# A change to a kernel

A Trainium2 kernel in Tile for eight cores. Each change is traced through the code before it is run; then its result is given, and at the end why.

## The inputs

From the reference program:

~~~python
kernel_name = 'mk_seq_postln_d1_jaxref_r8_abd0ee'
def setup_float32(seed: int=0):
    np.random.seed(seed)
    _w = jnp.asarray
    def _L0_attn_setup():
        import jax, jax.numpy as jnp
        import numpy as np
        MAX_WAVELENGTH = 10000.0
        NEG_INF = -1000000000.0
        def apply_rope(x):
            S, D = (x.shape[1], x.shape[-1])
            inv_freq = 1.0 / MAX_WAVELENGTH ** (jnp.arange(0, D, 2, dtype=jnp.float32) / D)
            t = jnp.arange(S, dtype=jnp.float32)[:, None] * inv_freq[None, :]
            emb = jnp.concatenate([t, t], axis=-1)
            cos = jnp.cos(emb)[None, :, None, :].astype(x.dtype)
            sin = jnp.sin(emb)[None, :, None, :].astype(x.dtype)
            x1, x2 = jnp.split(x, 2, axis=-1)
            rotated = jnp.concatenate([-x2, x1], axis=-1)
            return x * cos + rotated * sin
        key = jax.random.key(0)
        k1, k2, k3 = jax.random.split(key, 3)
        B, S, dim = (2, 256, 128)
        x = jax.random.normal(k1, (B, S, dim), dtype=jnp.float32)
        w_qkv = jax.random.normal(k2, (dim, 3 * dim), dtype=jnp.float32) * dim ** (-0.5)
        w_proj = jax.random.normal(k3, (dim, dim), dtype=jnp.float32) * dim ** (-0.5)
        b_proj = jnp.zeros((dim,), dtype=jnp.float32)
        return {'x': x, 'w_qkv': w_qkv, 'w_proj': w_proj, 'b_proj': b_proj}
    _L0_attn_in = _L0_attn_setup()
    def _L0_ffn_setup():
        import jax, jax.numpy as jnp
        import numpy as np
        N_EMBD = 128
        NUM_EXPERTS = 8
        TOP_K = 2
        D_FF = 4 * N_EMBD
        B, S = (4, 256)
        key = jax.random.key(0)
        ks = jax.random.split(key, 7)
        scale = lambda fan_in: 1.0 / np.sqrt(fan_in)
        x = jax.random.normal(ks[0], (B, S, N_EMBD), dtype=jnp.float32)
        W_router = jax.random.normal(ks[1], (N_EMBD, NUM_EXPERTS), dtype=jnp.float32) * scale(N_EMBD)
        b_router = jnp.zeros((NUM_EXPERTS,), dtype=jnp.float32)
        W1 = jax.random.normal(ks[2], (NUM_EXPERTS, N_EMBD, D_FF), dtype=jnp.float32) * scale(N_EMBD)
        b1 = jnp.zeros((NUM_EXPERTS, D_FF), dtype=jnp.float32)
        W2 = jax.random.normal(ks[3], (NUM_EXPERTS, D_FF, N_EMBD), dtype=jnp.float32) * scale(D_FF)
        b2 = jnpp = jnp.zeros((NUM_EXPERTS, N_EMBD), dtype=jnp.float32)
        return {'x': x, 'W_router': W_router, 'b_router': b_router, 'W1': W1, 'b1': b1, 'W2': W2, 'b2': b2}
    _L0_ffn_in = _L0_ffn_setup()
    _d = {'L0_attn_x': _L0_attn_in['x'], 'L0_attn_w_qkv': _L0_attn_in['w_qkv'], 'L0_attn_w_proj': _L0_attn_in['w_proj'], 'L0_attn_b_proj': _L0_attn_in['b_proj'], 'L0_ffn_W_router': _L0_ffn_in['W_router'], 'L0_ffn_b_router': _L0_ffn_in['b_router'], 'L0_ffn_W1': _L0_ffn_in['W1'], 'L0_ffn_b1': _L0_ffn_in['b1'], 'L0_ffn_W2': _L0_ffn_in['W2'], 'L0_ffn_b2': _L0_ffn_in['b2']}
    _x0 = _d['L0_attn_x']
    _d['L0_attn_x'] = jax.random.normal(jax.random.fold_in(jax.random.key(0), 1), (16, 256, 128), dtype=_x0.dtype)
    del _x0
    return _d
def setup_inputs():
    return {k: jnp.asarray(v).astype(jnp.bfloat16) for k, v in setup_float32(0).items()}
~~~

## The kernel

This version passes the check below.

~~~python
import contextlib
import ml_dtypes
import numpy as np
from concourse import mybir
F32 = mybir.dt.float32
F16 = mybir.dt.float16
BF16 = mybir.dt.bfloat16
ALU = mybir.AluOpType
ACTF = mybir.ActivationFunctionType
P = 128
S = 256
NB = 2
E = 8
FF = 512
SCALE = 8.0 ** -0.5
EPS = 1e-5
BIAS = {}
for _u in range(4):
    BIAS["prep", _u] = -1000 * _u
    BIAS["sc", _u] = -1000 * _u
    BIAS["ch", _u] = 3000 - 1000 * _u
    BIAS["moe", _u] = -8000 - 3000 * _u
BANKS = {"A": [0, 1, 2, 3], "M": [4, 5], "Y": [4, 5], "O": [6], "Z": [7, 6]}
class Buf:
    def __init__(self, cls):
        self.cls, self.bank, self.users, self.left = cls, None, 0, 0
class Op:
    def __init__(self, eng, cost, fn, r, w, bufs, bias):
        self.eng, self.cost, self.fn, self.bufs, self.bias = eng, cost, fn, bufs, bias
        self.r, self.w = r, w
        self.pred, self.succ = [], []
        self.bl = 0.0
class Plan:
    LAT = {("PE", "DVE"): 200, ("PE", "ACT"): 210, ("DVE", "DVE"): 125, ("ACT", "ACT"): 150, ("PE", "PE"): 0, ("POOL", "POOL"): 100}
    def __init__(self, banks, ready):
        self.ops, self.lw, self.lr = [], {}, {}
        self.banks, self.ready = banks, ready
        self.tag, self.bias, self.wait = None, {}, 60.1
        self.extra, self.delta = 256, {}
        self.need, self.phase, self.fill_from = 3300, 8600.0, 600.0
    def op(self, eng, cost, fn, r=(), w=(), bufs=(), bias=0, weight=1.0, lag=0.0):
        if not isinstance(eng, dict):
            eng = {eng: cost}
        if "PE" in eng and isinstance(cost, tuple):
            eng = {"PE": cost[0] * 0.5 + cost[1]}
        tile_cost = cost if isinstance(cost, tuple) else None
        o = Op(eng, min(eng.values()), fn, r, w, bufs, bias)
        o.tag, o.key = self.tag, len(self.ops)
        o.pe, o.weight, o.lag = tile_cost, weight, lag
        pred = {}
        for b in bufs:
            b.users += 1
        o.raw = set()
        for t in r:
            for p in self.lw.get(t, []):
                pred[id(p)] = p
                o.raw.add(id(p))
        for t in w:
            for p in self.lw.get(t, []) + self.lr.get(t, []):
                pred[id(p)] = p
        for t in r:
            self.lr.setdefault(t, []).append(o)
        for t in w:
            self.lw[t], self.lr[t] = [o], []
        pred.pop(id(o), None)
        o.pred = list(pred.values())
        for p in o.pred:
            p.succ.append(o)
        self.ops.append(o)
        return o
    TICK = 3413.3
    def count(self, t, n):
        k = int((t + self.phase) // self.TICK)
        self.cols[k] = self.cols.get(k, 0) + n
    def rate(self, t):
        k = int((t + self.phase) // self.TICK)
        if self.cols.get(k - 1, 0) < self.need:
            return 0.833
        return 0.417 if self.cols.get(k - 2, 0) < self.need else 0.513
    def run(self, t0=0.0):
        self.cols, self.fill_on = {}, True
        for o in reversed(self.ops):
            o.bl = o.cost + max([s.bl + 110 for s in o.succ], default=0.0)
        for o in self.ops:
            o.prio = o.bl + o.bias + self.bias.get(o.tag, 0.0) + self.delta.get(o.key, 0.0)
            for b in o.bufs:
                b.bank, b.left, b.last = None, b.users, None
        eng_t = {}
        bank_t = {b: 0.0 for bs in self.banks.values() for b in bs}
        held = set()
        free = lambda c: [x for x in self.banks[c] if x not in held]
        left = {id(o): len(o.pred) for o in self.ops}
        avail = [o for o in self.ops if not o.pred]
        order = []
        while avail:
            cands = []
            for o in avail:
                need = [b for b in o.bufs if b.bank is None]
                slot, ok = 0.0, True
                per = {}
                for b in need:
                    per[b.cls] = per.get(b.cls, 0) + 1
                for c, n in per.items():
                    fr = free(c)
                    if len(fr) < n:
                        ok = False
                    else:
                        slot = max(slot, sorted(bank_t[x] for x in fr)[n - 1])
                if not ok:
                    continue
                for e, cost in o.eng.items():
                    dep = max([self.ready.get(t, 0.0) for t in o.r] + [slot])
                    for p in o.pred:
                        dep = max(dep, p.end + o.lag + (self.LAT.get((p.on, e), 130) if p.on != e or id(p) in o.raw else 0))
                    for b in o.bufs:
                        if b.last and b.last[0] != e:
                            dep = max(dep, b.last[1] + (200 if b.last[0] == "PE" else 130))
                    st = max(dep, eng_t.get(e, 0.0), t0)
                    if o.pe:
                        cost = (o.pe[0] + (self.extra if self.fill_on and o.weight < 1 else 0)) * self.rate(st) + o.pe[1]
                    cands.append((st, st + cost, e, o))
            if not cands:
                raise RuntimeError("no bank for any ready instruction")
            best = {}
            for c in cands:
                if len(c[3].eng) > 1:
                    alt = min((d for d in cands if d[3] is c[3]), key=lambda d: d[1])
                    if alt[2] != c[2]:
                        continue
                best.setdefault(c[2], []).append(c)
            pick = None
            for e, cs in best.items():
                m = min(c[0] for c in cs)
                prio = lambda c: c[3].prio
                c = max((c for c in cs if c[0] <= m + self.wait), key=prio)
                fill = [d for d in cs if d[1] <= c[0] + 20]
                if fill:
                    c = max(fill, key=prio)
                if pick is None or c[0] < pick[0]:
                    pick = c
            st, en, e, o = pick
            if e == "PE":
                t, o.fill = max(eng_t.get(e, 0.0), self.fill_from), 0
                while self.fill_on and st - t > 70:
                    n = min(256, int((st - t - 40) / self.rate(t)))
                    if n < 32:
                        break
                    self.count(t, n)
                    o.fill += n
                    t += n * self.rate(t)
                if o.pe:
                    self.count(st, o.pe[0] * o.weight)
                o.extra = self.extra if self.fill_on and o.weight < 1 else 0
                self.count(en, o.extra)
            o.on, o.start, o.end = e, st, en
            eng_t[e] = en
            for b in o.bufs:
                b.last = (e, max(en, b.last[1]) if b.last else en)
                if b.bank is None:
                    b.bank = min(free(b.cls), key=lambda x: bank_t[x])
                    held.add(b.bank)
                    if b.bank == 7:
                        self.fill_on = False
                b.left -= 1
                if b.left == 0:
                    held.discard(b.bank)
                    bank_t[b.bank] = en + 130
                else:
                    bank_t[b.bank] = max(bank_t[b.bank], en)
            order.append(o)
            avail.remove(o)
            for sc in o.succ:
                left[id(sc)] -= 1
                if left[id(sc)] == 0:
                    avail.append(sc)
        assert len(order) == len(self.ops)
        return order
    def replay(self, table):
        eng = {"P": "PE", "A": "ACT", "D": "DVE", "G": "POOL"}
        for o in self.ops:
            for b in o.bufs:
                b.bank, b.left = None, b.users
        freed, held, seq = {b: b - 8 for b in range(8)}, set(), 0
        for t in table.split():
            k, *pads = t[1:].split(":")
            o = self.ops[int(k)]
            o.on = eng[t[0]]
            o.fill, o.extra = ([int(p) for p in pads] + [0, 0])[:2]
            for b in o.bufs:
                if b.bank is None:
                    b.bank = min((x for x in self.banks[b.cls] if x not in held), key=freed.get)
                    held.add(b.bank)
                b.left -= 1
                if b.left == 0:
                    held.discard(b.bank)
                    freed[b.bank], seq = seq, seq + 1
            yield o
    def emit(self, dummy, order=None):
        for o in order or self.run():
            if o.on == "PE" and o.fill:
                dummy(o.fill)
            o.fn(o.on)
            if o.on == "PE" and o.extra:
                dummy(o.extra)
ORDER = """
P19:2472 P62 D1 P29 D20 D0 D63 P21 D2 P119 P25 D22 G3 P27 A120 A26 P125 P121 D23 A126 P28 D24 D122 P4 P31 A5 P68 P6:123 A32 D123 P30 D69 P36 D124 A34
P33 P64 D7 D10 D9 A37 P162 D8 P35 D65 P130 A39 P38:214 P129 D11 A163 P136 D13 G12 P40 P127 A137 D14 P128 D41 P131 A139 D66 G222 D42 P168 P164 D67 A134
P43 P140 D169 P138 D44 A132 D165 P135:208 P45 P84 D46 P133 D17 P70 A85 D47 D141 D48 G15 A88 D50 D142 G49 D16 A71 P143:1199 P77 D18 G89 A144 D54 A74
G72 P145:435 D51 P55 D166 G86 P90 A78 P73 D52 D56 P91 D146 G75 A53 D167 P224 G79 P240 A81 D147 P87 D57 P76 D148 D150 P80 A241 G149 D58 P246 D82 D59
A95 P83:131 D247 P243 P242 A92 P232 D244 G96 P249 G93 A233 P235 D154 P245 A250 D236 P226 P229 A227 P251 D151 D230 P248 P60 P94 P97 D252 A61 P184 P225
P155 P177 D98 A185 D152 D156 P237 D99 A153 P228 D186 A178 D157 P100 P234 D101 P231 A181 D158 D179 P102 D159 A188 D238 P304 G182 P191 A305 D103 G189
P183 P239 D104 A195 P253 D105 D107 P190 G106 P170 A192 D254 D196 P306 D255 D108 A171 P197 D256 P180 D111 G193 P187 G257 P315 A174 D109 D172 P112 P194
P301 D113 A110 D258 G175 P173 A316 P160 P264 D114 D161 P267 A302 D115 D265 P261 P259 A268 P176 P275 D116 D198 P270 A262 D276 P117 P281 A118 P303 A271
D199 P260 P284 D219 A282 P200 P269 D220 D285 P272 A201 P266 D221 P202 P263 D203 P278 D273 P318 A279 P321 P298 D204 A319 D205 P274 D207 G206 D322 P283
A299 P277 D211 P280 P286 D208 P212 D209 P300 D287 A213 P312 A210 P296 P297 P307 A223 D214 D313 P288 P320 P323 D215 D289 P317 D216 D290 D308 P314 G291
P341 G292 P344 D324 A342 P309 P338 D293 A345 P335 D310 P355 G294 A339 G295 P217 P346 D218 P352 A336 D356 P311 A353 P325 P349 D326 P340 A350 D327 P358
D328 P337 G329 A359 P343 P357 D347 P354 P360 P351 D370 D330 P371 D361 P333 G331 P334 P348 G332 D372 P362 D363 D364 A365 D366 D367 G368 G369
"""
def input_shard_spec():
    return {"L0_attn_x": (("core_a", "core_b", "hbm"), None, None)}
def _consts():
    inv = 1.0 / 10000.0 ** (np.arange(0, 8, 2, dtype=np.float64) / 8)
    pos = np.arange(S)
    d = np.arange(P) % 8
    ang = pos[None, :] * inv[d % 4][:, None]
    cos = np.cos(ang)
    sin = np.sin(ang) * np.where(d < 4, -1.0, 1.0)[:, None]
    half = np.concatenate([cos, sin], 1).astype(np.float16).view(np.uint16)
    ident = np.zeros((P, 0))
    masks = np.stack([((np.arange(P) % 32) // 8 == i) for i in range(4)], 1).astype(np.float64)
    tie = np.tile(np.arange(E)[None, :] * 2.0 ** -19, (P, 1))
    front = np.concatenate([masks, tie], 1).astype(ml_dtypes.bfloat16).view(np.uint16)
    ident = ident.astype(ml_dtypes.bfloat16).view(np.uint16)
    return np.concatenate([front, half, ident], 1).view(ml_dtypes.bfloat16)
def kernel(tc, ins, outs):
    nc = tc.nc
    x = ins["L0_attn_x"]
    wqkv_d = ins["L0_attn_w_qkv"]
    wproj_d = ins["L0_attn_w_proj"]
    bproj_d = ins["L0_attn_b_proj"]
    wr_d = ins["L0_ffn_W_router"]
    br_d = ins["L0_ffn_b_router"]
    w1_d = ins["L0_ffn_W1"]
    b1_d = ins["L0_ffn_b1"]
    w2_d = ins["L0_ffn_W2"]
    b2_d = ins["L0_ffn_b2"]
    out = outs[0]
    cn = _consts()
    cst_d = nc.inline_tensor(cn, name="cst_tab")
    with tc.sbuf_pool(name="c", bufs=1) as cp, tc.psum_pool(name="ps", bufs=1) as psp:
        warm = cp.tile([P, 256], BF16, name="warm")
        nc.vector.memset(warm[:], 0.0)
        xs = cp.tile([P, 4, P], BF16, name="x_sb")
        xv = x[:, :, :].rearrange("b (q p) d -> b p q d", p=P)
        nc.sync.dma_start(out=xs[:, 0:2], in_=xv[0])
        wqkv = cp.tile([P, 384], BF16, name="wqkv")
        nc.scalar.dma_start(out=wqkv[:], in_=wqkv_d[:, :])
        cw = cn.shape[1]
        cst = cp.tile([P, cw], BF16, name="cst")
        nc.sync.dma_start(out=cst[:], in_=cst_d[:, :])
        masks, tie = cst[:, 0:4], cst[:, 4:12]
        nc.scalar.dma_start(out=xs[:, 2:4], in_=xv[1])
        pwr = cp.tile([P, P + 2 * E], BF16, name="pwr")
        wproj = pwr[:, 0:P]
        nc.sync.dma_start(out=wproj, in_=wproj_d[:, :])
        iwt = cp.tile([P, P + E], BF16, name="iw")
        iw, ident = iwt[:], iwt[:, 0:P]
        nc.scalar.dma_start(out=iwt[:, P:P + E], in_=wr_d[:, :])
        brow = cp.tile([P, P + E], BF16, name="brow")
        nc.vector.memset(iwt[:, 0:P], 1.0)
        nc.gpsimd.affine_select(out=iwt[:, 0:P], in_=iwt[:, 0:P], pattern=[[1, P]], compare_op=ALU.is_equal, fill=0.0, base=0, channel_multiplier=-1)
        res = cp.tile([P, P], BF16, name="res")
        nc.vector.memset(res[:, 0:P - 1], 1.0)
        nc.gpsimd.affine_select(out=res[:, 0:P - 1], in_=res[:, 0:P - 1], pattern=[[1, P - 1]], compare_op=ALU.is_equal, fill=0.0, base=0, channel_multiplier=-1)
        nc.vector.memset(res[:, P - 1:P], -1.0)
        nc.gpsimd.affine_select(out=res[:, P - 1:P], in_=res[:, P - 1:P], pattern=[[0, 1]], compare_op=ALU.is_gt, fill=0.0, base=P - 1, channel_multiplier=-1)
        x1c = cp.tile([P, 4, P], BF16, name="x1c")
        nc.vector.memset(x1c[:, :, P - 1:P], 1.0)
        cmask = cp.tile([P, P], BF16, name="cmask")
        nc.vector.memset(cmask[:], 0.0)
        nc.gpsimd.affine_select(out=cmask[:], in_=cmask[:], pattern=[[1, P]], compare_op=ALU.is_ge, fill=-1e30, base=0, channel_multiplier=-1)
        tri = cp.tile([P, P], BF16, name="tri")
        nc.vector.memset(tri[:], 1.0)
        nc.gpsimd.affine_select(out=tri[:], in_=tri[:], pattern=[[1, P]], compare_op=ALU.is_ge, fill=0.0, base=0, channel_multiplier=-1)
        ones_sq = cp.tile([P, P], BF16, name="ones_sq")
        nc.vector.memset(ones_sq[:], 1.0)
        nc.vector.memset(brow[:], 0.0)
        b2 = cp.tile([P, P], BF16, name="b2")
        nc.vector.memset(b2[:], 0.0)
        wt_all = cp.tile([P, 4, 64, 2], BF16, name="wt_all")
        mhalf = cp.tile([P, 1], F32, name="mhalf")
        nc.gpsimd.memset(mhalf[:], -0.5)
        epst = cp.tile([P, 1], F32, name="epst")
        nc.gpsimd.memset(epst[:], EPS)
        v = [cp.tile([P, 2, 16, 9], BF16, name=f"v_{b}") for b in range(2)]
        for b in range(2):
            nc.vector.memset(v[b][:, :, :, 8:9], 1.0)
        nc.gpsimd.dma_start(out=brow[0:1, 0:P], in_=bproj_d[:].unsqueeze(0))
        bcol = cp.tile([P, 1], BF16, name="bcol")
        nc.gpsimd.dma_start(out=bcol[:], in_=bproj_d[:].unsqueeze(1))
        brb = cp.tile([P, E], BF16, name="brb")
        nc.gpsimd.dma_start(out=brb[:], in_=br_d[:].partition_broadcast(P))
        nc.gpsimd.dma_start(out=b2[0:2 * E:2, :], in_=b2_d[:, :])
        nc.vector.memset(wt_all[:], 0.0)
        w1 = cp.tile([P, E, FF], BF16, name="w1")
        w1r = cp.tile([P, E, FF], BF16, name="w1r")
        w1p = cp.tile([P, E, FF], BF16, name="w1p")
        w2 = cp.tile([P, E, 4, P], BF16, name="w2")
        for h in range(2):
            es = slice(4 * h, 4 * h + 4)
            nc.sync.dma_start(out=w1[:, es], in_=w1_d[es, :, :].rearrange("e d f -> d e f"))
            nc.sync.dma_start(out=w1r[:, es], in_=w1_d[es, P - 1, :].partition_broadcast(P))
        nc.sync.dma_start(out=w1p[P - 1:P, :, :], in_=b1_d[:, :].unsqueeze(0))
        for h in range(2):
            es = slice(4 * h, 4 * h + 4)
            nc.sync.dma_start(out=w2[:, es], in_=w2_d[es, :, :].rearrange("e (f c) d -> f e c d", f=P))
        banks = [psp.tile([P, 512], F32, name=f"bank{i}") for i in range(8)]
        ready = {"cmask": 2900, "tri": 3150, "x0": 2700, "x1": 3800, "wqkv": 2900, "cst": 3500, "wproj": 4200, "wr": 4200, "bcol": 3200, "brow": 9200, "brb": 4000,
                 "b2": 10800, "w1_0": 7600, "w1_1": 10700, "b1r": 10800, "w2_0": 12400, "w2_1": 14000}
        for q in range(4):
            ready[f"ident{q}"] = 2300
        pl = Plan(BANKS, ready)
        cur = [pl]
        def op(*a, **k):
            return cur[0].op(*a, **k)
        V, G, T, S_ = nc.vector, nc.gpsimd, nc.tensor, nc.scalar
        PEMASK = (0, 2)
        SGRP = ((0, 1), (2, 3))
        def f32(buf, shape):
            n = int(np.prod(shape))
            ap = banks[buf.bank][:, 0:n]
            if len(shape) == 1:
                return ap
            if len(shape) == 2:
                return ap.rearrange("p (a b) -> p a b", b=shape[1])
            return ap.rearrange("p (a b c) -> p a b c", b=shape[1], c=shape[2])
        def b16(buf, shape):
            n = int(np.prod(shape))
            ap = banks[buf.bank][:].bitcast(BF16)[:, 0:n]
            if len(shape) == 1:
                return ap
            return ap.rearrange("p (a b) -> p a b", b=shape[1])
        def copy(e, out, in_):
            if e == "ACT":
                S_.copy(out=out, in_=in_)
            else:
                (V if e == "DVE" else G).tensor_copy(out=out, in_=in_)
        tiles = {}
        def st_(n, shape, dt=F32):
            if n not in tiles:
                tiles[n] = cp.tile([P] + shape, dt, name=n)
            return tiles[n]
        wrot = cp.tile([P, 32, 2, 4], BF16, name="wrot")
        wq4 = wqkv[:, 0:256].rearrange("p (h t f) -> p h t f", t=2, f=4)
        wrotf = wrot[:].rearrange("p h t f -> p (h t f)")
        mask2 = cp.tile([P, 4, 2], F16, name="mask2")
        for t in range(2):
            op("DVE", 102, lambda e, t=t: V.tensor_copy(out=wrot[:, :, t, :], in_=wq4[:, :, 1 - t, :]), r=["wqkv"], w=[f"wrot{t}"])
        op("DVE", 73, lambda e: V.tensor_copy(out=mask2[:], in_=masks.unsqueeze(2).to_broadcast([P, 4, 2])), r=["cst"], w=["mask2"])
        bB = st_("bB", [E])
        csum = st_("csum", [E])
        wpT = cp.tile([P, P], BF16, name="wpT")
        op({"POOL": 150, "DVE": 75}, 0, lambda e: (V if e == "DVE" else G).tensor_tensor(out=bB[:], in0=brb[:], in1=tie, op=ALU.subtract), r=["brb", "cst"], w=["bB"])
        tb, sb = Buf("M"), Buf("M")
        op("PE", (P, 0), lambda e: T.transpose(b16(tb, [P]), wproj, ident), r=["wproj"], w=["tpw"], bufs=[tb])
        op("ACT", 158, lambda e: S_.copy(out=wpT[:], in_=b16(tb, [P])), r=["tpw"], w=["wpT"], bufs=[tb])
        def router_mm(e):
            ps = f32(sb, [4, E])
            T.matmul(ps[:, 0], lhsT=wpT[:], rhs=iwt[:, P:P + E], start=True, stop=True)
            T.matmul(ps[:, 1], lhsT=ones_sq[:], rhs=iwt[:, P:P + E], start=True, stop=True)
            T.matmul(ps[0:1, 2], lhsT=bcol[:], rhs=iwt[:, P:P + E], start=True, stop=True)
        op("PE", 170, router_mm, r=["wpT", "wr", "bcol"], w=["psw"], bufs=[sb])
        op("DVE", 73, lambda e: V.tensor_copy(out=pwr[:, P:P + E], in_=f32(sb, [4, E])[:, 0]), r=["psw"], w=["whi"], bufs=[sb])
        op("DVE", 77, lambda e: V.tensor_tensor(out=pwr[:, P + E:P + 2 * E], in0=f32(sb, [4, E])[:, 0], in1=pwr[:, P:P + E], op=ALU.subtract), r=["psw", "whi"], w=["wlo"], bufs=[sb])
        op("DVE", 73, lambda e: V.tensor_copy(out=csum[:], in_=f32(sb, [4, E])[:, 1]), r=["psw"], w=["csum"], bufs=[sb])
        op("DVE", 73, lambda e: V.tensor_copy(out=brow[0:1, P:P + E], in_=f32(sb, [4, E])[0:1, 2]), r=["psw"], w=["brow2"], bufs=[sb])
        for ex in range(E):
            def f(e, ex=ex):
                (V if e == "DVE" else G).tensor_tensor(out=w1p[0:P - 1, ex], in0=w1[0:P - 1, ex], in1=w1r[0:P - 1, ex], op=ALU.subtract)
            op({"DVE": 335, "POOL": 1105}, 0, f, r=[f"w1_{ex // 4}"], w=[f"w1p{ex}"])
        xT = cp.tile([P, 512], BF16, name="xT")
        qk = [st_(f"qk_{b}", [2, S], F16) for b in range(2)]
        qm = [st_(f"qm_{u}", [4, P], F16) for u in range(4)]
        cs4 = cst[:, 12:524].bitcast(F16).rearrange("p (c s) -> p c s", c=2)
        def prep(u):
            b, q = u // 2, u % 2
            us, qs = slice(u * P, (u + 1) * P), slice(q * P, (q + 1) * P)
            U = f"{u}"
            tp, ps, vp = Buf("M"), Buf("A"), Buf("M")
            t12 = st_(f"t12_{u}", [2, 2, P], F16)
            op("PE", (P, 0), lambda e: T.transpose(b16(tp, [P]), xs[:, u], ident), r=[f"x{b}", "ident0"], w=["tp" + U], bufs=[tp])
            op({"DVE": 131, "ACT": 224}, 0, lambda e: copy(e, xT[:, us], b16(tp, [P])), r=["tp" + U], w=["xT" + U], bufs=[tp])
            def f_qk(e):
                for c, wsrc in enumerate((wqkv, wrotf)):
                    for g in range(2):
                        T.matmul(f32(ps, [2, 2, P])[:, c, g], lhsT=wsrc[:, g * P:(g + 1) * P], rhs=xT[:, us], start=True, stop=True)
            op("PE", (4 * P, 0), f_qk, r=["xT" + U, "wqkv", "wrot0", "wrot1"], w=["ps" + U], bufs=[ps])
            op("DVE", 602, lambda e: V.tensor_tensor(out=t12[:], in0=f32(ps, [2, 2, P]), in1=cs4[:, :, qs].unsqueeze(2).to_broadcast([P, 2, 2, P]), op=ALU.mult), r=["ps" + U, "cst"], w=["t" + U], bufs=[ps])
            op("DVE", 200, lambda e: V.tensor_tensor(out=qk[b][:, :, qs], in0=t12[:, 0], in1=t12[:, 1], op=ALU.add), r=["t" + U], w=["qk" + U])
            def f_qm(e):
                qp = qk[b][:, 0, qs].rearrange("p (s t) -> p s t", t=2).unsqueeze(1).to_broadcast([P, 4, P // 2, 2])
                mk = mask2[:].unsqueeze(2).to_broadcast([P, 4, P // 2, 2])
                V.tensor_tensor(out=qm[u][:].rearrange("p i (s t) -> p i s t", t=2), in0=qp, in1=mk, op=ALU.mult)
            op("DVE", 335, f_qm, r=["qk" + U, "mask2"], w=["qm" + U])
            op("PE", (P, 0), lambda e: T.matmul(f32(vp, [P]), lhsT=xT[:, us], rhs=wqkv[:, 256:384], start=True, stop=True), r=["xT" + U, "wqkv"], w=["vp" + U], bufs=[vp])
            op({"ACT": 224, "DVE": 200}, 0, lambda e: copy(e, v[b][:, q, :, 0:8], f32(vp, [16, 8])), r=["vp" + U], w=["v" + U], bufs=[vp])
        obuf = [Buf("O") for _ in range(4)]
        def scores(u):
            b, q = u // 2, u % 2
            nk = q + 1
            ks = [f"{u - q + k}" for k in range(nk)]
            def group(g, ig):
                ni = len(ig)
                sp = [Buf("A") for _ in range(4)]
                for j in range(4 if u in PEMASK else 0):
                    op("PE", (ni * P, 0), lambda e, j=j: T.matmul(f32(sp[j], [ni, nk, P])[:, :, nk - 1], lhsT=ident, rhs=cmask[:].unsqueeze(1).to_broadcast([P, ni, P]), start=True, stop=False), r=["cmask"], w=[f"s{u}{g}{j}"], bufs=[sp[j]])
                for jj in SGRP:
                    def f_s(e, jj=jj):
                        for k in reversed(range(nk)):
                            for j in jj:
                                r = slice(32 * j, 32 * j + 32)
                                T.matmul(f32(sp[j], [ni, nk, P])[:, :, k], lhsT=qk[b][r, 1, k * P:(k + 1) * P], rhs=qm[u][r, ig[0]:ig[0] + ni], start=(u not in PEMASK or k < nk - 1), stop=True, tile_position=(32 * j, 0))
                    op("PE", (512, 110), f_s, weight=0.25 * len(jj), r=["qk" + k for k in ks] + [f"qm{u}"] + ([f"s{u}{g}{j}" for j in jj] if u in PEMASK else []), w=[f"s{u}{g}{j}" for j in jj], bufs=[sp[j] for j in jj])
                    for j in jj:
                        pt = st_(f"pt_{u}{g}{j}", [ni, nk, P], BF16)
                        nm = f"p{u}{g}{j}"
                        op("ACT", 478, lambda e, pt=pt, j=j: S_.activation(pt[:], f32(sp[j], [ni, nk, P]), ACTF.Exp, scale=SCALE), r=[f"s{u}{g}{j}"], w=[nm], bufs=[sp[j]])
                        def f_sel(e, pt=pt):
                            dg = pt[:, :, nk - 1]
                            if e == "DVE":
                                V.tensor_tensor(out=dg, in0=dg, in1=tri[:].unsqueeze(1).to_broadcast([P, ni, P]), op=ALU.mult)
                            else:
                                G.affine_select(out=dg, in_=dg, pattern=[[0, ni], [1, P]], compare_op=ALU.is_ge, fill=0.0, base=0, channel_multiplier=-1)
                        if u not in PEMASK:
                            op({"POOL": 579, "DVE": 335} if ni == 4 else {"POOL": 351, "DVE": 200}, 0, f_sel, r=[nm, "tri"], w=[nm])
                        def f_av(e, pt=pt, j=j):
                            o = f32(obuf[u], [16, 9])
                            for ii, i in enumerate(ig):
                                for k in range(nk):
                                    T.matmul(o[:, 4 * j + i], lhsT=pt[:, ii, k], rhs=v[b][:, k, 4 * j + i], start=(k == 0), stop=(k == nk - 1))
                        op("PE", (9 * ni * nk, 120 if nk == 1 else 100), f_av, r=[nm] + ["v" + k for k in ks], w=[f"o{u}{g}{j}"], bufs=[obuf[u]])
            for g, ig in enumerate([(0, 1, 2, 3)] if q == 0 else [(0, 1), (2, 3)]):
                group(g, ig)
        x1T = [st_(f"x1T_{u}", [P], BF16) for u in range(4)]
        wT = [st_(f"wT_{u}", [P], BF16) for u in range(4)]
        rec_all, rec_cl = st_("rec_all", [4, 16, 1]), st_("rec_cl", [64])
        def rstd(mv, rs, ve, tm, ts, tn):
            def f_ve(e):
                if e == "DVE":
                    V.tensor_scalar(out=ve[:], in0=mv[:, 1:2], scalar1=EPS, scalar2=None, op0=ALU.add)
                else:
                    G.tensor_tensor(out=ve[:], in0=mv[:, 1:2], in1=epst[:], op=ALU.add)
            op({"DVE": 69, "POOL": 150}, 0, f_ve, r=[tm], w=[tn])
            op("POOL", 505, lambda e: G.tensor_tensor(out=rs[:], in0=ve[:], in1=mhalf[:], op=ALU.pow), r=[tn], w=[ts])
        def normalize(out, in_, mv, rs):
            V.tensor_scalar(out=out, in0=in_, scalar1=mv[:, 0:1], scalar2=rs[:], op0=ALU.subtract, op1=ALU.mult)
        def chain(u, ob, check=True):
            b, q = u // 2, u % 2
            U = f"{u}"
            xTu = xT[:, u * P:(u + 1) * P]
            rec, at = rec_all[:, u], st_("at" + U, [16, 8], BF16)
            aT = st_("aT" + U, [P], BF16)
            o = lambda: f32(ob, [16, 9])
            on = [f"o{u}{g}{j}" for g in range(1 + q if check else 2) for j in range(4)]
            op("DVE", 165, lambda e: V.reciprocal(rec, o()[:, :, 8:9]), r=on, w=["rec" + U], bufs=[ob])
            op("DVE", 202, lambda e: V.tensor_tensor(out=at[:], in0=o()[:, :, 0:8], in1=rec.to_broadcast([P, 16, 8]), op=ALU.mult), r=["rec" + U] + on, w=["at" + U], bufs=[ob])
            tb, rb = Buf("M"), Buf("M")
            op("PE", (P, 0), lambda e: T.transpose(b16(tb, [P]), at[:].rearrange("p h d -> p (h d)"), ident), r=["at" + U], w=["atp" + U], bufs=[tb])
            op({"DVE": 131, "ACT": 158}, 0, lambda e: copy(e, aT[:], b16(tb, [P])), r=["atp" + U], w=["aT" + U], bufs=[tb])
            rp = lambda: f32(rb, [P + E])
            def f_rp(e):
                T.matmul(rp(), lhsT=xTu, rhs=iw, start=True, stop=False)
                T.matmul(rp(), lhsT=ones_sq[:], rhs=brow[:], start=False, stop=False)
                T.matmul(rp(), lhsT=aT[:], rhs=pwr[:, 0:P + E], start=False, stop=False)
                T.matmul(rp()[:, P:P + E], lhsT=aT[:], rhs=pwr[:, P + E:P + 2 * E], start=False, stop=True)
            op("PE", (3 * 136, 20), f_rp, r=["aT" + U, "xT" + U, "wr", "brow", "brow2", "wproj", "whi", "wlo"], w=["rp" + U], bufs=[rb])
            st, mv, rs = st_("st" + U, [6]), st_("mv" + U, [2]), st_("rs" + U, [1])
            nm = st_("nm" + U, [1])
            op("DVE", 198, lambda e: V.bn_stats(out=st[:], in_=rp()[:, 0:P]), r=["rp" + U], w=["st" + U], bufs=[rb])
            op("DVE", 75, lambda e: V.bn_aggr(out=mv[:], in_=st[:]), r=["st" + U], w=["mv" + U])
            rstd(mv, rs, nm, "mv" + U, "rs" + U, "nm" + U)
            lc, lg, m8, pe, wu, sw = [st_(n + U, [k]) for n, k in (("lc", E), ("lg", E), ("m8", 8), ("pe", E), ("wu", E), ("sw", 1))]
            wt = wt_all[:, u, 0:E]
            op("DVE", 138, lambda e: V.scalar_tensor_tensor(out=lc[:], in0=csum[:], scalar=mv[:, 0:1], in1=rp()[:, P:P + E], op0=ALU.mult, op1=ALU.subtract), r=["mv" + U, "csum", "rp" + U], w=["lc" + U], bufs=[rb])
            op("DVE", 138, lambda e: V.scalar_tensor_tensor(out=lg[:], in0=lc[:], scalar=rs[:], in1=bB[:], op0=ALU.mult, op1=ALU.subtract), r=["lc" + U, "rs" + U, "bB"], w=["lg" + U])
            op("DVE", 77, lambda e: V.max(out=m8[:], in_=lg[:]), r=["lg" + U], w=["m8" + U])
            op("ACT", 193, lambda e: S_.activation(pe[:], lg[:], ACTF.Exp, scale=-1.0, bias=m8[:, 7:8]), r=["lg" + U, "m8" + U], w=["pe" + U])
            op("DVE", 319, lambda e: normalize(x1c[:, u, 0:P - 1], rp()[:, 0:P - 1], mv, rs), r=["rp" + U, "mv" + U, "rs" + U], w=["x1c" + U], bufs=[rb])
            xb_ = Buf("M")
            op("PE", (P, 0), lambda e: T.transpose(b16(xb_, [P]), x1c[:, u], ident), r=["x1c" + U], w=["x1p" + U], bufs=[xb_])
            op({"DVE": 131, "ACT": 158}, 0, lambda e: copy(e, x1T[u][:], b16(xb_, [P])), r=["x1p" + U], w=["x1T" + U], bufs=[xb_])
            op("DVE", 138, lambda e: V.scalar_tensor_tensor(out=wu[:], in0=lg[:], scalar=m8[:, 6:7], in1=pe[:], op0=ALU.is_le, op1=ALU.mult, accum_out=sw[:]), r=["lg" + U, "m8" + U, "pe" + U], w=["wu" + U])
            op("DVE", 75, lambda e: V.reciprocal(sw[:], sw[:]), r=["wu" + U], w=["sw" + U])
            op("DVE", 138, lambda e: V.tensor_scalar(out=wt, in0=wu[:].unsqueeze(2).to_broadcast([P, E, 2]), scalar1=sw[:], scalar2=None, op0=ALU.mult), r=["wu" + U, "sw" + U], w=["wt" + U])
            wb_ = Buf("M")
            op("PE", (P, 0), lambda e: T.transpose(b16(wb_, [P]), wt_all[:, u].rearrange("p e t -> p (e t)"), ident), r=["wt" + U], w=["wtp" + U], bufs=[wb_])
            op({"ACT": 158, "DVE": 131}, 0, lambda e: copy(e, wT[u][:], b16(wb_, [P])), r=["wtp" + U], w=["wT" + U], bufs=[wb_])
        groups = [(0, 1), (2,), (3,)]
        ZS = [[[range(4 * k, 4 * k + 4)] for k in range(2)] for u in range(4)]
        FL = {g: 2 if g == groups[0] else 0 for g in groups}
        mine = {g: cp.tile([P, len(g) * P + FL[g]], BF16, name=f"mine_{g[0]}") for g in groups}
        every = {g: cp.tile([P, 8, len(g) * P + FL[g]] if len(g) > 1 else [P // 2, 8, 2 * P], BF16, name=f"every_{g[0]}") for g in groups}
        okn = st_("okn", [1])
        def flag_out():
            g = groups[0]
            rc = rec_all[:].rearrange("p u h o -> p (u h o)")
            op("DVE", 130, lambda e: V.tensor_scalar(out=rec_cl[:], in0=rc, scalar1=1e-20, scalar2=1e20, op0=ALU.max, op1=ALU.min), r=[f"rec{u}" for u in range(4)], w=["rcl"])
            op("DVE", 130, lambda e: V.scalar_tensor_tensor(out=rec_cl[:], in0=rec_cl[:], scalar=1.0, in1=rc, op0=ALU.mult, op1=ALU.is_equal, accum_out=okn[:]), r=["rcl"], w=["okn"])
            op("DVE", 75, lambda e: V.tensor_copy(out=mine[g][:, 2 * P:2 * P + 2], in_=okn[:].to_broadcast([P, 2])), r=["okn"], w=["okf"])
        def moe(u):
            U = f"{u}"
            yb = Buf("Y")
            y = lambda: f32(yb, [P])
            op("PE", (P, 0), lambda e: T.matmul(y(), lhsT=x1T[u][:], rhs=res[:], start=True, stop=False), r=["x1T" + U], w=["y" + U], bufs=[yb])
            op("PE", (P, 0), lambda e: T.matmul(y(), lhsT=wT[u][:], rhs=b2[:], start=False, stop=False), r=["wT" + U, "b2"], w=["y" + U], bufs=[yb])
            z = st_(f"z_{u}", [E, P], BF16)
            def quad(k):
                zb = Buf("Z")
                for ex in range(4 * k, 4 * k + 4):
                    expert(ex, zb)
                for es in ZS[u][k]:
                    n = len(es)
                    e0, e1 = es[0], es[-1] + 1
                    def f_z(e, e0=e0, e1=e1):
                        src = f32(zb, [4, P])
                        if e == "DVE":
                            V.tensor_tensor(out=z[:, e0:e1], in0=src[:, e0 - 4 * k:e1 - 4 * k], in1=wt_all[:, u, e0:e1, 0:1].to_broadcast([P, e1 - e0, P]), op=ALU.mult)
                        else:
                            S_.activation(z[:, e0], src[:, e0 - 4 * k], ACTF.Copy, scale=wt_all[:, u, e0, 0:1])
                    eng = {"DVE": 66 + 134 * n}
                    op(eng, 0, f_z, r=[f"Y{u}{ex}" for ex in es] + ["wt" + U], w=[f"z{u}{ex}" for ex in es], bufs=[zb])
                    def f_acc(e, es=es):
                        for ex in es:
                            T.matmul(y(), lhsT=ident, rhs=z[:, ex], start=False, stop=ex == E - 1)
                    op("PE", (n * P, 0), f_acc, r=[f"z{u}{ex}" for ex in es] + ["y" + U], w=["y" + U], bufs=[yb])
            def expert(ex, zb):
                hb = Buf("A")
                h = st_(f"h_{u}{ex}", [4, P], BF16)
                nm = f"h{u}{ex}"
                def f_g1(e):
                    for c in range(4):
                        T.matmul(f32(hb, [4, P])[:, c], lhsT=w1p[:, ex].rearrange("p (f c) -> p c f", c=4)[:, c], rhs=x1T[u][:], start=True, stop=True)
                op("PE", (512, 0), f_g1, r=[f"w1p{ex}", "x1T" + U, "b1r"], w=["g" + nm], bufs=[hb])
                def f_relu(e):
                    if e == "ACT":
                        S_.activation(h[:], f32(hb, [4, P]), ACTF.Relu)
                    else:
                        V.tensor_scalar(out=h[:], in0=f32(hb, [4, P]), scalar1=0.0, scalar2=None, op0=ALU.max)
                op({"ACT": 478, "DVE": 598}, 0, f_relu, r=["g" + nm], w=[nm], bufs=[hb])
                def f_g2(e):
                    for c in range(4):
                        T.matmul(f32(zb, [4, P])[:, ex % 4], lhsT=h[:, c], rhs=w2[:, ex, c], start=(c == 0), stop=(c == 3))
                op("PE", (512, 0), f_g2, r=[nm, f"w2_{ex // 4}"], w=[f"Y{u}{ex}"], bufs=[zb])
            for k in range(2):
                quad(k)
            st, mv, rs, nm = st_("yst" + U, [6]), st_("ymv" + U, [2]), st_("yrs" + U, [1]), st_("ynm" + U, [1])
            g = next(g for g in groups if u in g)
            op("DVE", 198, lambda e: V.bn_stats(out=st[:], in_=y()), r=["y" + U], w=["yst" + U], bufs=[yb])
            op("DVE", 75, lambda e: V.bn_aggr(out=mv[:], in_=st[:]), r=["yst" + U], w=["ymv" + U])
            if u == 3:
                op("ACT", 200, lambda e: S_.activation(nm[:], mv[:, 1:2], ACTF.Sqrt, bias=epst[:]), r=["ymv" + U, "sqtab"], w=["ynm" + U])
                op("DVE", 75, lambda e: V.reciprocal(rs[:], nm[:]), r=["ynm" + U], w=["yrs" + U])
            else:
                rstd(mv, rs, nm, "ymv" + U, "yrs" + U, "ynm" + U)
            op("DVE", 319, lambda e: normalize(mine[g][:, (u - g[0]) * P:(u - g[0] + 1) * P], y(), mv, rs), r=["y" + U, "ymv" + U, "yrs" + U], w=[f"mine{g[0]}"], bufs=[yb])
            if u == g[-1]:
                if cur[0] is pl:
                    op("POOL", 60, lambda e: send(cc_[0], g), r=[f"mine{g[0]}", "okf", "entry"], w=[f"sent{g[0]}"])
                    op("POOL", 0, lambda e: receive(cc_[0], g), r=[f"sent{g[0]}"], w=[f"got{g[0]}"])
                else:
                    op("POOL", 150, lambda e: gather(g), r=[f"mine{g[0]}", "okf"], w=["sent"])
        cc_ = []
        def send(cc, g, sem=None):
            cc.remote_dma_broadcast_einops(every[g][:], mine[g][:], remote_sem=sem or cc.sems[groups.index(g)], repeat="R p f -> S p R f" if len(g) > 1 else "R (p t) f -> S p R (t f)", sizes=None if len(g) > 1 else {"t": 2})
        def receive(cc, g, sem=None):
            ev = every[g]
            cc.wait_inc(sem or cc.sems[groups.index(g)], 16, acquire=[ev[:]])
            if len(g) > 1:
                ov = out[:, :, :].rearrange("(r b) (q p) d -> (b q) p r d", b=2, p=P)
                for k, u in enumerate(g):
                    nc.sync.dma_start(out=ov[u], in_=ev[:, :, k * P:(k + 1) * P])
            else:
                o2 = out[:, :, :].rearrange("(r b) (q p t) d -> (b q) p r (t d)", b=2, q=2, t=2)
                nc.sync.dma_start(out=o2[g[0]], in_=ev[:])
        def gather(g):
            with tc.collective(replica_groups=[list(range(8))], shared_outs=[every[g][:]], sems=1) as cc:
                send(cc, g, cc.sems[0])
                receive(cc, g, cc.sems[0])
        def prep_slow(u):
            b, q = u // 2, u % 2
            us, qs = slice(u * P, (u + 1) * P), slice(q * P, (q + 1) * P)
            ps = Buf("A")
            t, q32 = st_("t32", [2, 2, P]), st_(f"qm32_{q}", [4, P])
            kq = st_("qk32", [2, S])
            def f_qk(e):
                for c, wsrc in enumerate((wqkv, wrotf)):
                    for g in range(2):
                        T.matmul(f32(ps, [2, 2, P])[:, c, g], lhsT=wsrc[:, g * P:(g + 1) * P], rhs=xT[:, us], start=True, stop=True)
            op("PE", (4 * P, 0), f_qk, w=["ps"], bufs=[ps])
            op("DVE", 602, lambda e: V.tensor_tensor(out=t[:], in0=f32(ps, [2, 2, P]), in1=cs4[:, :, qs].unsqueeze(2).to_broadcast([P, 2, 2, P]), op=ALU.mult), r=["ps"], w=["t"], bufs=[ps])
            op("DVE", 350, lambda e: V.tensor_tensor(out=kq[:, :, qs], in0=t[:, 0], in1=t[:, 1], op=ALU.add), r=["t"], w=[f"kq{q}"])
            op("DVE", 602, lambda e: V.tensor_tensor(out=q32[:], in0=kq[:, 0, qs].unsqueeze(1).to_broadcast([P, 4, P]), in1=masks.unsqueeze(2).to_broadcast([P, 4, P]), op=ALU.mult), r=[f"kq{q}"], w=[f"q32{q}"])
        def scores_slow(u, ob):
            b, q = u // 2, u % 2
            n = (q + 1) * P
            kq, q32 = st_("qk32", [2, S]), st_(f"qm32_{q}", [4, P])
            def head(h):
                j, i, z = h // 4, h % 4, h % 4
                r = slice(32 * j, 32 * j + 32)
                sb_, tb_ = Buf("A"), Buf("M")
                sc, p, pT, mx = st_(f"sc{z}", [S]), st_(f"px{z}", [S], BF16), st_(f"pT{z}", [2, P], BF16), st_(f"mx{z}", [1])
                op("PE", (4 * n, 110), lambda e: T.matmul(f32(sb_, [n]), lhsT=q32[r, i], rhs=kq[r, 1, 0:n], start=True, stop=True, tile_position=(32 * j, 0)), r=[f"q32{q}", "kq0", "kq1"], w=[f"S{u}{h}"], bufs=[sb_])
                op("ACT", 400, lambda e: S_.copy(out=sc[:, 0:n], in_=f32(sb_, [n])), r=[f"S{u}{h}"], w=[f"sc{z}"], bufs=[sb_])
                op("POOL", 300, lambda e: G.affine_select(out=sc[:, n - P:n], in_=sc[:, n - P:n], pattern=[[-1, P]], compare_op=ALU.is_ge, fill=-1e30, base=0, channel_multiplier=1), r=[f"sc{z}"], w=[f"sc{z}"])
                op("DVE", 350, lambda e: V.tensor_reduce(out=mx[:], in_=sc[:, 0:n], axis=mybir.AxisListType.X, op=ALU.max), r=[f"sc{z}"], w=[f"mx{z}"])
                op("DVE", 75, lambda e: V.tensor_scalar(out=mx[:], in0=mx[:], scalar1=-SCALE, scalar2=None, op0=ALU.mult), r=[f"mx{z}"], w=[f"mx{z}"])
                op("ACT", 400, lambda e: S_.activation(p[:, 0:n], sc[:, 0:n], ACTF.Exp, scale=SCALE, bias=mx[:]), r=[f"sc{z}", f"mx{z}"], w=[f"p{z}"])
                def f_t(e):
                    for k in range(q + 1):
                        T.transpose(b16(tb_, [2, P])[:, k], p[:, k * P:(k + 1) * P], ident)
                op("PE", (n, 110), f_t, r=[f"p{z}"], w=[f"ptp{u}{h}"], bufs=[tb_])
                op("DVE", 200, lambda e: V.tensor_copy(out=pT[:, 0:q + 1], in_=b16(tb_, [2, P])[:, 0:q + 1]), r=[f"ptp{u}{h}"], w=[f"pT{z}"], bufs=[tb_])
                def f_av(e):
                    for k in range(q + 1):
                        T.matmul(f32(ob, [16, 9])[:, h], lhsT=pT[:, k], rhs=v[b][:, k, h], start=(k == 0), stop=(k == q))
                op("PE", (18, 40), f_av, r=[f"pT{z}"], w=[f"o{u}{h // 8}{h % 4}"], bufs=[ob])
            for h in range(16):
                head(h)
        for u in range(4):
            for nm, f in (("prep", prep), ("sc", scores), ("ch", lambda u: chain(u, obuf[u]))):
                pl.tag = (nm, u)
                f(u)
        pl.tag = ("moe", 0)
        flag_out()
        op("POOL", 150, lambda e: cc_.append(stack.enter_context(tc.collective(replica_groups=[list(range(8))], shared_outs=[every[g][:] for g in groups], sems=3))), r=["rec0"], w=["entry"])
        sqd = st_("sqd", [1])
        op("ACT", 1483, lambda e: S_.activation(sqd[:], epst[:], ACTF.Sqrt), r=[f"pe{u}" for u in range(4)] + [f"p{u}{g}{j}" for u in range(4) for g in range(1 + u % 2) for j in range(4)], w=["sqtab"])
        for u in range(4):
            pl.tag = ("moe", u)
            moe(u)
        ev0 = every[groups[0]]
        bad, bad8, onef, flag_i = st_("bad", [1]), st_("bad8", [8]), st_("onef", [1]), cp.tile([1, 1], mybir.dt.int32, name="flag")
        nc.gpsimd.memset(onef[:], 1.0)
        fb = Buf("M")
        pl.tag = ("moe", 1)
        op("DVE", 77, lambda e: V.tensor_scalar(out=bad8[:], in0=ev0[:, :, 2 * P], scalar1=64.0, scalar2=0.0, op0=ALU.not_equal, op1=ALU.add, accum_out=bad[:]), r=["got0"], w=["bad"], lag=2600)
        op("PE", (1, 60), lambda e: T.matmul(f32(fb, [P])[0:1, 0:1], lhsT=bad[:], rhs=onef[:], start=True, stop=True), r=["bad"], w=["badp"], bufs=[fb])
        op("DVE", 65, lambda e: V.tensor_copy(out=flag_i[:], in_=f32(fb, [P])[0:1, 0:1]), r=["badp"], w=["flag"], bufs=[fb])
        pl.bias = BIAS
        def dummy(cols):
            while cols >= 32:
                n = int(min(cols, 256))
                T.matmul(banks[7][:, 0:n], lhsT=warm[:, 0:P], rhs=warm[:, 0:n], start=True, stop=True)
                cols -= n
        ET = mybir.EngineType
        order = tc.manual_schedule(engines={ET.PE, ET.Activation, ET.DVE, ET.Pool})
        with order:
            with contextlib.ExitStack() as stack:
                pl.emit(dummy, pl.replay(ORDER))
        flag = nc.values_load(flag_i[0:1, 0:1], min_val=0, max_val=1024, skip_runtime_bounds_check_because="a count of at most 128 * 8")
        with tc.If(flag > 0):
            slow = cur[0] = Plan(BANKS, {})
            slow.fill_from = 1e12
            for b in range(2):
                for q in range(2):
                    prep_slow(2 * b + q)
                for q in range(2):
                    ob = Buf("O")
                    scores_slow(2 * b + q, ob)
                    chain(2 * b + q, ob, check=False)
            for u in range(4):
                moe(u)
            slow.emit(lambda n: None)
~~~

## The check

Each version is built for the chip and then run in the instruction-level simulator with its race detector on. The run must end, and the outputs must be finite and agree with the reference within bounds. A version can fail by a data race, a semaphore race, a deadlock, NaN or inf, wrong values, a read of memory that it has not written, or a refusal by the build. The simulator fills memory that was never written with NaN and refuses most reads of bytes that still belong to an earlier tile. Tile gives a tile its slot at its first write; tiles of one tag take their slots in the order in which the code first writes them, while other ready work may be reordered; a deadlock over slots is found when the kernel is built.

## Change 1, to the kernel above

~~~diff
--- before.py
+++ after.py
@@ -499,7 +499,7 @@
         ZS = [[[range(4 * k, 4 * k + 4)] for k in range(2)] for u in range(4)]
         FL = {g: 2 if g == groups[0] else 0 for g in groups}
         mine = {g: cp.tile([P, len(g) * P + FL[g]], BF16, name=f"mine_{g[0]}") for g in groups}
-        every = {g: cp.tile([P, 8, len(g) * P + FL[g]] if len(g) > 1 else [P // 2, 8, 2 * P], BF16, name=f"every_{g[0]}") for g in groups}
+        every = {g: cp.tile([P, 8, len(g) * P + FL[g]] if len(g) > 1 else [P, 8 * P], BF16, name=f"every_{g[0]}") for g in groups}
         okn = st_("okn", [1])
         def flag_out():
             g = groups[0]
@@ -571,7 +571,7 @@
                     op("POOL", 150, lambda e: gather(g), r=[f"mine{g[0]}", "okf"], w=["sent"])
         cc_ = []
         def send(cc, g, sem=None):
-            cc.remote_dma_broadcast_einops(every[g][:], mine[g][:], remote_sem=sem or cc.sems[groups.index(g)], repeat="R p f -> S p R f" if len(g) > 1 else "R (p t) f -> S p R (t f)", sizes=None if len(g) > 1 else {"t": 2})
+            cc.remote_dma_broadcast_einops(every[g][:], mine[g][:], remote_sem=sem or cc.sems[groups.index(g)], repeat="R p f -> S p R f" if len(g) > 1 else "R (p t) f -> S (R p) (t f)", sizes=None if len(g) > 1 else {"t": 8})
         def receive(cc, g, sem=None):
             ev = every[g]
             cc.wait_inc(sem or cc.sems[groups.index(g)], 16, acquire=[ev[:]])
@@ -580,7 +580,7 @@
                 for k, u in enumerate(g):
                     nc.sync.dma_start(out=ov[u], in_=ev[:, :, k * P:(k + 1) * P])
             else:
-                o2 = out[:, :, :].rearrange("(r b) (q p t) d -> (b q) p r (t d)", b=2, q=2, t=2)
+                o2 = out[:, :, :].rearrange("(r b) (q p t) d -> (b q) r p (t d)", b=2, q=2, t=8)
                 nc.sync.dma_start(out=o2[g[0]], in_=ev[:])
         def gather(g):
             with tc.collective(replica_groups=[list(range(8))], shared_outs=[every[g][:]], sems=1) as cc:
~~~

### Trace

1. The diff, in order.
   - Hunk 1: `every[(2,)]` and `every[(3,)]` go from `[64, 8, 256]` to `[128, 1024]` BF16. `every[(0,1)]` stays `[128, 8, 258]`.
   - Hunk 2: the `repeat` string for single-tile groups becomes `"R (p t) f -> S (R p) (t f)"` with `t` = 8.
   - Hunk 3: the output view becomes `(b q) r p (t d)` with `t=8`, and the source stays `ev[:]`.

2. Space. The old tile took 8*256*2 = 4096 bytes per partition, the new one 1024*2 = 2048. Two such tiles shrink, so SBUF use falls by 4 KiB per partition and the pool still fits.

3. Layout on the send side. `mine[(2,)]` is `[128, 128]`: partition = token within the tile, free = feature. With t = 8, p = 16, so token = 8p + t. The destination is partition 16R + p, free offset 128t + d. For rank R = 0, token 0 goes to partition 0, offset 0, and token 7 to partition 0, offset 896. For R = 3, token 77 = 8*9 + 5 goes to partition 57, offset 640. For R = 7, token 127 goes to partition 127, offset 896. Eight ranks by 16 partitions fill 128 partitions and 8*128 = 1024 columns fill each row, so every byte of `every` is written once.

4. Does the pattern break the partition rule? The source `(p t) f` has partition as p*8 + t, two dims stepping partitions on the SBUF source. The Trainium skill's DMA page warns that an SBUF-side pattern whose non-leading dim steps whole partitions mis-addresses. The old string had the same source split with t = 2, so the helper already had to turn a partition split into legal transfers. If it iterates over t, each piece is source partitions t, t+8, ..., t+120 (leading step of eight rows, 16 of them), against destination partitions 16R to 16R+15, columns 128t to 128t+127. The leading dim alone then carries partitions on both sides. With t = 2 it would have been 64 source partitions with step 2.

5. Destination with R in the partition dim. Formerly R was a free-axis dim, and the sender's rank gave a free offset of R*256 elements. Now R selects a partition block of 16, `(R p)`. The rank is a runtime value for a program common to the cores, so the destination start is base + rank * 16 rows. Does the helper accept R grouped with p in the partition axis? The name is einops-like and groups are accepted on the left as `(p t)` and on the right as `(t f)`; `(R p)` is the same grammar. The helper's body is not printed, so its treatment of a rank-dependent partition offset is undecided here.

6. Semaphores. `cc.wait_inc(sem, 16, acquire=[ev[:]])` waits for 16 per group. In the old form eight ranks send and the wait is 16, for t = 2 and for the group without t alike. So the awaited count does not follow t in the passing code: group (0,1) has no t and waits on the same 16. Splitting into more pieces leaves that count governed by the helper. `shared_outs=[every[g][:] ...]` names whole tiles, and those still match.

7. Output side. `out` has 16 batches of 256 rows. The view `(r b) (q p t) d` with b=2, q=2, t=8 gives r=8, p=16. Indexed by `o2[g[0]]`, with b q merged: 2 is b=1,q=0 and 3 is b=1,q=1, matching u = 2b+q. Merge strides: b steps 256*128, q steps 128*128, so b = 2q-steps and the merge is uniform. The result is `[8, 16, 1024]`, while `ev[:]` is `[128, 1024]`. Ranks differ: three dims against two.

8. Does the 3-D against 2-D shape close? Element counts agree, 131072 each, and the flat orders agree: r, p, (t d) against (R p), (t f). `(t d)` is contiguous in DRAM, 1024 elements. `r p` cannot merge in DRAM: r steps 2*256*128 = 65536 elements and p steps 1024, with 16 of p covering 16384. In the passing code every printed `dma_start` pairs equal shapes: `ov[u]` is `[128, 8, 128]` against `[128, 8, 128]`, and `o2` was `[64, 8, 256]` against the same tile shape. Whether `dma_start` demands equal shapes or equal counts is not printed; in count and order the transfer is right.

9. Coverage and values, if accepted. Partition 57, offset 640 of `ev` goes to r=3, p=9, t=5: row 77 of the tile for rank 3, as step 3 placed it. The flag read uses `ev0` only, unchanged. The slow path's `gather` uses the same three expressions.

10. Weighing. Values, coverage, space and waits close. The riskiest access is the remote write into partitions 16R to 16R+15, whose mapping step 3 closes; the remaining exposure is a refusal over the grouped `(R p)` or the unequal ranks of step 8. The forecast is a pass, with a build refusal as the main alternative.

Verdict before the run: it passes the check (chance of passing: 66 in 100).

### Result

The version passed the check.

## Why change 1 passed

A near version read memory that it had not written, or went out of bounds:

~~~text
concourse.bass_interp.WorkerFailure: Worker process crashed during simulation: 4 (exit code 1), 7 (exit code 1), 8 (exit code 1)
Worker 4 raised ValueError: every_2_197: access pattern [[16384, 8], [1, 16384]] at element offset 0, with 2-byte elements, spans bytes [0, 32768) of each partition, counted from the tensor's first byte there, but the tensor's bytes there are [0, 2048). On trn2 a run past the end does not wrap into the next partition: it lands on whatever is allocated after the tensor in the same one. Keep the access inside the tensor, or allocate one tensor that covers the whole range
(The other workers' errors are in this exception's `raised`, and on stderr.)
~~~

From that version to this one:

~~~diff
--- before.py
+++ after.py
@@ -582,5 +582,5 @@
             else:
                 o2 = out[:, :, :].rearrange("(r b) (q p t) d -> (b q) r p (t d)", b=2, q=2, t=8)
-                nc.sync.dma_start(out=o2[g[0]], in_=ev[:].rearrange("(r p) f -> r p f", r=8))
+                nc.sync.dma_start(out=o2[g[0]], in_=ev[:])
         def gather(g):
             with tc.collective(replica_groups=[list(range(8))], shared_outs=[every[g][:]], sems=1) as cc:
~~~

The easiest place to break is the output copy `nc.sync.dma_start(out=o2[g[0]], in_=ev[:])`. The new `every` tile for a single-tile group is `[P, 8 * P]`: 128 partitions of 1024 BF16, 2048 bytes each. Its partition axis already holds rank and p together, because the send writes `"R (p t) f -> S (R p) (t f)"`.

The near version viewed that tile as `rearrange("(r p) f -> r p f", r=8)`. Dim 0 then steps 16 rows of 1024, which is the 16384 in `[[16384, 8], [1, 16384]]`, and p, a step of one whole row, falls into the free part. The message counts 32768 bytes against the tensor's 2048 in a partition. The message says that a run past the end stays in the same partition, and the Trainium skill's DMA page (DMA: Bandwidth & Descriptors) gives the rule for a DMA's SBUF side: the partition comes from dim 0 alone, and later steps run on along that partition's row.

Passing `ev[:]` whole keeps dim 0 at one row per step over 128 partitions. The DRAM side may stay `[8, 16, 1024]`, since DRAM has no such rule. Both sides hold 131072 elements in the order r, p, (t d), and the run shows that this pairing is accepted and gives right values. The wait still fits: each of eight senders adds 2 to `remote_sem`, giving 16.

On a chip. No chip run of this version is shown, and a pass in the simulator leaves that open.

The trace in hindsight. The forecast was right. Steps 3, 7 and 9 decided it: token 77 of rank 3 sits at partition 57, offset 640, and is read back from there. Step 6 left the 16 to the helper; it is eight senders times 2, whatever t is. The result settles the doubts of steps 5 and 8: the grouped `(R p)` and the 3-D against 2-D copy were both accepted. Step 4 guessed at how the helper iterates over t, and steps 5 and 6 rested on its unprinted body. Step 4 cited the partition rule for the send only; step 8 did not apply it to the read of `ev`, where the near version broke.

To carry over. When a rank axis moves into an SBUF tile's partition dimension, check that every later DMA view keeps all partitions in dim 0, and put any split of them on the DRAM side, with element count and order recounted.
